# A change to a kernel

A Trainium2 kernel in raw Bass. Each change is traced through the code before it is run; then its result is given, and at the end why.

## The inputs

From the reference program:

~~~python
kernel_name = 'mk_xattn_ffn_d1_seqx_r4_41db5a'
~~~

The reference program's inputs, by name, type and shape:

~~~text
x: float32 [8, 256, 256]
ctx_1024: float32 [8, 120, 256]
mask_SxS2_bk1: bool [256, 120]
mask_BxS2_bf0: bool [8, 120]
L0_xattn_Wq: float32 [256, 256]
L0_xattn_bq: float32 [256]
L0_xattn_Wk: float32 [256, 256]
L0_xattn_bk: float32 [256]
L0_xattn_Wv: float32 [256, 256]
L0_xattn_bv: float32 [256]
L0_xattn_Wo: float32 [256, 256]
L0_xattn_bo: float32 [256]
L0_ffn_router_w: float32 [256, 8]
L0_ffn_router_b: float32 [8]
L0_ffn_expert_w: float32 [8, 256, 256]
L0_ffn_expert_b: float32 [8, 256]
~~~

## The kernel

This version passes the check below. Parts that the changes do not touch are left out, as marked.

~~~python
from contextlib import ExitStack
import concourse.bass as bass
from concourse import mybir
F32 = mybir.dt.float32
F32R = mybir.dt.float32r
BF16 = mybir.dt.bfloat16
U8 = mybir.dt.uint8
U32 = mybir.dt.uint32
I32 = mybir.dt.int32
ALU = mybir.AluOpType
ACT = mybir.ActivationFunctionType
AX_X = mybir.AxisListType.X
P = 128
BIG = float(2 ** 100)
EPS = 1e-5
def xattn_moe_kernel(nc, x, ctx_in, attn_mask, key_mask, Wq, Wk, Wv, Wo, bq_bk, bv, bo,
                     router_w, router_b, expert_w, expert_b, out):
    B, T, D = x.shape
    S = key_mask.shape[0] - 8
    E = router_w.shape[1]
    H = 16
    DK = D // H
    SCALE = 1.0 / float(DK) ** 0.5
    KC = D // P
    TH = T // P
    G = 4
    NQ = H // G
    NP = TH * 2
# ... lines 29 to 48 stand in the diff
            return es.enter_context(nc.sbuf_tensor(name, shape, dt))
        def sem(name):
            return es.enter_context(nc.semaphore(name))
        identf = sb("identf", [P, P])
# ... lines 53 to 58 left out
        mhalf = sb("mhalf", [P, TH])
        w_nat = sb("w_nat", [P, 4, KC, D])
        e_nat = sb("e_nat", [P, E, D])
        eH = sb("eH", [P, KC, E, D], F32R)
        eL = sb("eL", [P, KC, E, D], F32R)
# ... lines 64 to 68 left out
        eb = sb("eb", [E, D])
# ... lines 70 to 73 left out
        xr = sb("xr", [P, NT, CW])
# ... lines 75 to 94 left out
        ou = sb("ou", [P, H // G, T])
        rd = sb("rd", [P, TH, H])
        on = sb("on", [P, TH, D])
# ... lines 98 to 118 stand in the diff
        trin = sb("trin", [P, E, E])
        sbk = sb("sbk", [P, E])
# ... lines 121 to 139 stand in the diff
        lg = sb("lg", [P, TH, E])
        mx8 = sb("mx8", [P, TH, 8])
        ix8 = sb("ix8", [P, TH, 8], U32)
        ixf = sb("ixf", [P, TH])
# ... lines 144 to 151 stand in the diff
        RT = ps[6]
        RTk = RT[:, :].rearrange("p (k t) -> p k t", k=KC)
        TRk = TR[:, :].rearrange("p (k t) -> p k t", k=KC)
        PJk = PJ[:, :].rearrange("p (k t) -> p k t", k=KC)
        OVg = OV[:, :].rearrange("p (g t) -> p g t", g=2)
# ... lines 157 to 182 stand in the diff
            return slice(TH * b, TH * b + TH)
        @block.sync
        def _(sp):
# ... lines 186 to 195 left out
            sp.dma_start(rb_b[:, :], router_b.partition_broadcast(P)).then_inc(s("d_bias"), 16)
            sp.dma_start(eb[:, :], expert_b).then_inc(s("d_bias"), 16)
            sp.dma_start(r_nat[:, :, :], router_w.rearrange("(k p) e -> p k e", p=P)).then_inc(s("d_bias"), 16)
            for b in range(2, B):
# ... lines 200 to 207 stand in the diff
            sp.wait_ge(s("v_eb"), 1)
            sp.dma_start(bias_d.rearrange("n e d -> e n d"), ebs[:, :, :].bitcast(F32)).then_inc(s("d_ebs"), 16)
# ... lines 210 to 233 stand in the diff
            pool.memset(identf[:, :], 0.0).then_inc(c, 1)
# ... lines 235 to 251 left out
            pool.affine_select(out=sel[:, :, :], in_=sel[:, :, :], compare_op=ALU.not_equal, fill=1.0,
                               base=0, pattern=[[-1, M0], [0, S]], channel_multiplier=1).then_inc(c, 1)
            def late_constants():
                n = s("c_late")
                pool.iota(iota8[:, :], pattern=[[1, E]], base=0, channel_multiplier=0,
                          allow_small_or_imprecise_dtypes=True).then_inc(n, 1)
                pool.memset(utri[:, :], 1.0).then_inc(n, 1)
                pool.memset(tri8[:, :, :], 1.0).then_inc(n, 1)
# ... lines 260 to 275 stand in the diff
                                   base=0, pattern=[[1, E], [-1, E]], channel_multiplier=0).then_inc(n, 1)
            def rsqrt1(b):
                pool.wait_ge(s("v_ve1"), b + 1)
                if b >= 1:
                    pool.wait_ge(s("v_xn"), b)
                pool.tensor_tensor(rs1[:, :], ve1[:, :], mhalf[:, :], ALU.pow).then_inc(s("g_r1"), 1)
            def add_bo(b):
                if b == 0:
                    pool.wait_ge(s("d_bias"), 16 * 5)
                pool.wait_ge(s("v_xn"), b + 1)
                pool.tensor_tensor(xr[:, tiles(b), 0:D], xr[:, tiles(b), 0:D], bo_b[:, :].unsqueeze(1).to_broadcast([P, TH, D]),
# ... lines 287 to 301 stand in the diff
                    ap=hb[:, j % HR, C_ID:C_ID + 1].bitcast(U32), axis=0), ob[:, j % HR, :], None,
                    bounds_check=B * T - 1, oob_is_err=False).then_inc(s(f"d_o{j % HR}"), 16)
# ... lines 304 to 306 left out
                pool.tensor_copy(eH[:, k, e0:e0 + 2, :], e_nat[:, e0:e0 + 2, :]).then_inc(s("g_eH"), 1)
# ... lines 308 to 314 left out
            for i in ITER:
                A, C = i + 2, i - 1
                if i == -1:
                    late_constants()
                if A + 1 < B:
                    rsqrt1(A + 1)
# ... lines 321 to 346 stand in the diff
        RTb = RT[:, 0:KC * T // 2].bitcast(BF16).rearrange("p (c t) -> p c t", c=KC)
        @block.tensor
        def _(pe):
            def three(out_ap, l, r):
                n = 0
                for k in range(KC):
                    for a, c in ((l[0], r[0]), (l[0], r[1]), (l[1], r[0])):
                        n += 1
                        t = pe.matmul(out_ap, a(k), c(k), start=(n == 1), stop=(n == 3 * KC))
                return t
            def turn4(bank, src):
                for k in range(KC):
                    for h in range(TH):
                        t = pe.transpose(bank[:, k, h * P:(h + 1) * P], src(h, k), identf[:, :])
                return t
# ... lines 362 to 439 left out
            def c_out_turn(b):
                pe.wait_ge(s("a_ov"), 2 * b + 2)
                for h, bank in enumerate((TR, PJ)):
                    if h == 0:
                        read("v_va", b + 3)
                    else:
                        read("v_x1", b - 1)
                        read("v_qL", b + 2)
                    for g in range(H // G):
                        t = pe.transpose(bank[:, g * P:(g + 1) * P], ou[:, g, h * P:(h + 1) * P], identf[:, :])
                    t.then_inc(s("p_ot"), 1)
            def c_norm_turn(b):
                pe.wait_ge(s("v_on"), TH * (b + 1))
                turn4(TRk, lambda h, k: on[:, h, k * P:(k + 1) * P]).then_inc(s("p_on"), 1)
            def c_project(b):
                pe.wait_ge(s("a_oT"), b + 1)
                if b == 0:
                    pe.wait_ge(s("d_w3"), 16)
                for h in range(TH):
                    t = full(PJk[:, h, :], lambda k: oT[:, k, h * P:(h + 1) * P], lambda k: w_nat[:, 3, k, :])
# ... lines 460 to 477 stand in the diff
            def r_ranks(b):
                pe.wait_ge(s("v_oh"), b + 1)
                if b >= 1:
                    pe.wait_ge(s("v_slot"), b)
# ... lines 482 to 526 stand in the diff
                    if m >= 2:
                        pe.wait_ge(s("v_by"), m - 1)
                    prod = PROD[m % 2].rearrange("p (o d) -> p o d", o=1)
                    pe.matmul(prod, oner[:, :], ebp[:, bass.ds(e, 1), :], start=True, stop=False)
                    for k in range(KC):
                        pe.matmul(prod, bH[:, m % 3, k, :], eH[:, k, bass.ds(e, 1), :], start=False, stop=False)
# ... lines 533 to 557 stand in the diff
            def keep_warm(n):
# ... lines 559 to 569 left out
            for i in ITER:
                A, M, C, R = i + 2, i + 1, i - 1, i - 2
                isA, isM, isS, isC, isR = (0 <= n < B for n in (A, M, i, C, R))
                for f in range(NF):
                    if f == 0:
                        if isS:
                            st(i, 0)
                        if i == -1:
                            mx(M, 0)
                            read("v_va", M)
                            a_keys(A)
# ... lines 581 to 589 stand in the diff
                            mx(M, 0)
                    if f == 3:
# ... lines 592 to 603 stand in the diff
                                pe.wait_ge(s("v_on"), TH * C + 2)
                            read("v_qL", M)
                            a_x_turn(A)
                    if f == 4:
                        if isS:
                            st(i, 1)
                        if i == -1:
# ... lines 611 to 625 stand in the diff
                    if f == 6:
# ... lines 627 to 675 stand in the diff
                    if b or e:
                        act.wait_ge(s("p_pv"), NQ * b + 2 * e - 1 + r // 2)
                    act.activation(pr[:, r, :, :], SC[r][0:S, :], ACT.Exp, scale=SCALE).then_inc(s("a_exp"), 1)
# ... lines 679 to 701 left out
            def gate_exp(b):
                act.wait_ge(s("v_lc"), b + 1)
                act.activation(le[:, :, :], lc[:, :, :], ACT.Exp).then_inc(s("a_le"), 1)
            def norm_high(b):
                act.wait_ge(s("p_on"), b + 1)
                if b >= 1:
                    act.wait_ge(s("p_op"), b)
                act.activation(oT[:, :, :], TR[:, :], ACT.Copy).then_inc(s("a_oT"), 1)
            def hidden_high(b):
                act.wait_ge(s("p_hT"), b + 1)
# ... lines 712 to 734 stand in the diff
                act.activation(kpf[:, :], kp8[:, :], ACT.Copy, scale=-BIG).then_inc(s("a_mk"), 1)
                act.wait_ge(s("a_mk"), 2)
                mask_table(0)
            def mask_table(b):
                act.activation(tT[:, b, :, :], amf[:, :].unsqueeze(1).to_broadcast([P, KC, T]), ACT.Identity,
                               bias=kpf[:, b:b + 1]).then_inc(s("a_tT"), 1)
# ... lines 741 to 770 left out
            for i in ITER:
                A, M, C, R = i + 2, i + 1, i - 1, i - 2
                isA, isM, isS, isC, isR = (0 <= n < B for n in (A, M, i, C, R))
                for f in range(NF):
# ... lines 775 to 788 stand in the diff
                            keys_masked_high(A)
# ... lines 790 to 796 stand in the diff
                        if i == -1:
# ... lines 798 to 803 left out
                    if f == 5:
                        if isR:
                            gate_exp(R)
                        if isC:
                            norm_high(C)
# ... lines 809 to 816 stand in the diff
                            max_copy(M)
# ... lines 818 to 821 left out
                        if A + 1 < B:
# ... lines 823 to 832 stand in the diff
            def link(ins):
                cnt[0] += 1
                ins.then_inc(s("dve"), 1)
                v.wait_ge(s("dve"), cnt[0])
# ... lines 837 to 892 left out
            def route_logits(b):
# ... lines 894 to 903 left out
                link(i)
                link(v.tensor_scalar(ixf[:, :], ix8[:, :, 0], float(E - 1), None, ALU.min))
# ... lines 906 to 936 stand in the diff
                link(v.tensor_tensor(trin[:, :, :], tri8[:, :, :], nblk[:, :].unsqueeze(1).to_broadcast([P, E, E]), ALU.mult))
                link(v.tensor_reduce(sbk[:, :], trin[:, :, :], AX_X, ALU.add))
# ... lines 939 to 953 stand in the diff
                for r in range(NP):
                    v.wait_ge(s("p_mx"), 2 * NP * b + NP * h + r + 1)
# ... lines 956 to 958 left out
            def normalise(b):
# ... lines 960 to 969 left out
            def residual(b):
                v.wait_ge(s("p_op"), b + 1)
                v.wait_ge(s("g_xbo"), b + 1)
                v.tensor_tensor(xr[:, tiles(b), 0:D], xr[:, tiles(b), 0:D], PJk, ALU.add).then_inc(s("v_x1"), 1)
                v.wait_ge(s("v_x1"), b + 1)
                if b >= 1:
                    v.wait_ge(s("g_r2"), b)
# ... lines 977 to 1014 stand in the diff
            ln1_apply(0)
            v.wait_ge(s("d_bqk"), 16)
# ... lines 1017 to 1022 left out
            for i in ITER:
                A, M, C, R = i + 2, i + 1, i - 1, i - 2
                isA, isM, isS, isC, isR = (0 <= n < B for n in (A, M, i, C, R))
                for f in range(NF):
                    if f == 0:
                        if i == -1:
                            maxima(M, 0)
# ... lines 1030 to 1067 stand in the diff
                    if f == 6:
# ... lines 1069 to 1075 stand in the diff
                        if A + 1 < B:
# ... lines 1077 to 1097 stand in the diff
def _layouts(np, inputs):
    i = {n.replace("L0_xattn_", "").replace("L0_ffn_", ""): np.asarray(a) for n, a in inputs.items()}
    D, H = i["Wq"].shape[0], 16
    DK = D // H
# ... lines 1102 to 1104 left out
    B, S = ctx.shape[1:]
# ... lines 1106 to 1132 left out
~~~

## The check

Each version is built for the chip and then run in the instruction-level simulator with its race detector on. The run must end, and the outputs must be finite and agree with the reference within bounds. A version can fail by a data race, a semaphore race, a deadlock, NaN or inf, wrong values, a read of memory that it has not written, or a refusal by the build. The simulator fills memory that was never written with NaN and refuses most reads of bytes that still belong to an earlier tile.

## Change 1, to the kernel above

~~~diff
--- before.py
+++ after.py
@@ -29,20 +29,20 @@
     NF = 8
     NT = B * TH
     M0 = 8
-    SB = B - 2
-    NS = SB * TH
-    NB = NS + E - 1
+    FB = (0, 5, B)
+    NSP = [(FB[p + 1] - FB[p]) * TH for p in range(2)]
+    NBP = [n + E - 1 for n in NSP]
+    NB = sum(NBP)
     EP = E // 2
-    NU = TH * EP
     HR = 8
-    CW = D + 4
-    C_RS, C_NB, C_GATE, C_ID = D, D + 1, D + 2, D + 3
+    CW = 2 * D + 2
+    C_HN, C_GATE, C_ID = D, 2 * D, 2 * D + 1
+    NS = max(NSP)
     CAPR = P + NS * P
     U0 = CAPR // P
-    EARLY = 6
     es = ExitStack()
     bias_d = nc.dram_tensor("expert_bias_parts", [2, E, D], F32).ap()
-    rows_d = nc.dram_tensor("rows_by_expert", [E * CAPR, CW], F32).ap()
+    rows_d = [nc.dram_tensor(f"rows_by_expert_{p}", [E * CAPR, CW], F32).ap() for p in range(2)]
     out_rows = out.rearrange("b t d -> (b t) d")
     with es:
         def sb(name, shape, dt=F32):
@@ -98,21 +98,19 @@
         oT = sb("oT", [P, KC, T])
         st2 = sb("st2", [P, TH, 6])
         mv2 = sb("mv2", [P, TH, 2])
-        rs2 = sb("rs2", [P, TH])
+        rs2 = sb("rs2", [P, NT])
+        nb2 = sb("nb2", [P, NT])
         ve2 = sb("ve2", [P, TH])
-        hn = sb("hn", [P, TH, D])
         hT = sb("hT", [P, KC, T])
-        hH = sb("hH", [P, B - SB, KC, T], F32R)
-        hL = sb("hL", [P, B - SB, KC, T], F32R)
         utri = sb("utri", [P, P], BF16)
         onesb = sb("onesb", [P, P], BF16)
         tri8 = sb("tri8", [P, E, E])
         j128 = sb("j128", [P, E, NS])
-        jblk = sb("jblk", [P, NB])
-        jrow = sb("jrow", [P, NB])
+        jblk = sb("jblk", [P, NBP[0]])
+        jrow = sb("jrow", [P, NBP[0]])
         zer = sb("zer", [P, CW])
         oh = sb("oh", [P, NT, E], BF16)
-        cum = sb("cum", [P, NS + 1, E], BF16)
+        cum = sb("cum", [P, NT + 2, E], BF16)
         tot = sb("tot", [P, E])
         cmpn = sb("cmpn", [P, E, NS])
         nblk = sb("nblk", [P, E])
@@ -121,19 +119,18 @@
         endb = sb("endb", [P, E])
         first = sb("first", [P, E])
         rk = sb("rk", [P, TH, E])
-        slot = sb("slot", [P, NS], U32)
-        done = sb("done", [P, NB, E + 1])
-        mine = sb("mine", [P, NB, E])
-        place = sb("place", [P, NB, E])
-        bef = sb("bef", [P, NB])
+        slot = sb("slot", [P, NT], U32)
+        done = sb("done", [P, NBP[0], E + 1])
+        mine = sb("mine", [P, NBP[0], E])
+        place = sb("place", [P, NBP[0], E])
+        bef = sb("bef", [P, NBP[0]])
         be = sb("be", [P, NB], I32)
         ra = sb("ra", [P, NB], I32)
         hb = sb("hb", [P, HR, CW])
-        hnb = sb("hnb", [P, 2, D])
         ob = e_nat[:, 0:HR, :]
         ebs = sb("ebs", [E, 2, D], F32R)
-        ebp = sb("ebp", [33, E, D], F32R)
-        oner = sb("oner", [33, P], F32R)
+        ebp = sb("ebp", [P, E, D], F32R)
+        oner = sb("oner", [P, P], F32R)
         warm = sb("warm", [P, 512], BF16)
         bH = sb("bH", [P, 3, KC, P], F32R)
         bL = sb("bL", [P, 3, KC, P], F32R)
@@ -144,8 +141,6 @@
         lc = sb("lc", [P, TH, E])
         le = sb("le", [P, TH, E])
         sm = sb("sm", [P, TH])
-        dsp = sb("dsp", [P, 2, TH, E])
-        dT = sb("dT", [E, T])
         ps = [es.enter_context(nc.psum_tensor(f"ps{i}", [P, 512], F32)) for i in range(8)]
         TR, PJ, OV = ps[0], ps[1], ps[7]
         SC = ps[2:6]
@@ -157,26 +152,28 @@
         def tile_row(r):
             return slice(32 * r, 32 * r + 32)
         NCONST = 12
-        NLATE = 13
+        NLATE = 15
         S_ = {}
         def s(name):
             if name not in S_:
                 S_[name] = sem(name)
             return S_[name]
-        for n in ("d_w0 d_w1 d_w2 d_w3 d_e d_bqk d_mk d_bias d_z d_c0 d_c1 d_out d_sc d_ebs d_ebp "
-                  "c_pool c_late c_warm c_dve p_dn v_dn a_T a_dT g_eH g_e a_mk a_kbH a_kbL "
-                  "g_r1 g_r2 p_xT p_q p_k p_v p_st p_pv p_mx p_T p_ot p_on p_op p_hT p_lg p_dT p_bs "
-                  "a_tT a_xT a_qH a_kH a_exp a_oT a_hT a_hH a_hn a_le "
-                  "v_ve1 v_xn v_qL v_kL v_va v_mx v_on v_x1 v_ve2 v_nb v_hL v_lc v_oh v_dsp v_acc "
-                  "a_ov g_xbo p_rk v_slot v_be a_eb v_eb a_hb p_bT a_bH v_bL p_by v_by "
+        for n in ("d_w0 d_w1 d_w2 d_w3 d_e d_bqk d_mk d_bias d_z0 d_z1 d_c0 d_c1 d_sc0 d_sc1 d_ebs d_ebp "
+                  "c_pool c_late c_warm c_dve a_T g_eH g_e a_mk a_kbH a_kbL "
+                  "g_r1 g_r2 p_xT p_q p_k p_v p_st p_pv p_mx p_T p_ot p_on p_op p_hT p_lg "
+                  "a_tT a_xT a_qH a_kH a_exp a_oT a_hT a_hn a_le "
+                  "v_ve1 v_xn v_qL v_kL v_va v_mx v_on v_x1 v_ve2 v_nb v_lc v_oh "
+                  "a_ov g_xbo p_rk v_slot v_be a_eb v_eb p_bT a_bH v_bL p_by v_by "
                   "dve").split() + [f"d_x{b}" for b in range(B)] + [f"d_hb{i}" for i in range(HR)] + [f"d_o{i}" for i in range(HR)]:
             s(n)
         block = es.enter_context(nc.Block())
-        ITER = range(-1, B + 2)
-        UB = [(OV, PJ)[n % 2] for n in range(NU)] + [(OV, PJ, TR)[n % 3] for n in range(NU)]
-        def unit(u):
-            b, n = SB + u // NU, u % NU
-            return b, n // TH, n % TH, UB[u]
+        ITER = range(-1, B)
+        def phase(b):
+            return int(b >= FB[1])
+        def phase_of_block(j):
+            return int(j >= NBP[0])
+        def place_in_cum(t):
+            return t + phase(t // TH)
         TURN = [SC[0][:, 0:D], SC[1][:, 0:D]]
         PROD = [SC[2][:, 0:D], SC[3][:, 0:D]]
         def tiles(b):
@@ -200,8 +197,8 @@
                 load(b)
             sp.dma_start(e_nat[:, :, :], expert_w.rearrange("e (k p) d -> k p e d", p=P)[0]).then_inc(s("d_e"), 16)
             sp.wait_ge(s("c_dve"), 2)
-            sp.dma_start(rows_d.rearrange("(e r) d -> r e d", e=E)[0:P],
-                         zer[:, :].unsqueeze(1).to_broadcast([P, E, CW])).then_inc(s("d_z"), 16)
+            zeros = zer[:, :].unsqueeze(1).to_broadcast([P, E, CW])
+            sp.dma_start(rows_d[0].rearrange("(e r) d -> r e d", e=E)[0:P], zeros).then_inc(s("d_z0"), 16)
             sp.wait_ge(s("g_e"), EP)
             sp.dma_start(e_nat[:, :, :], expert_w.rearrange("e (k p) d -> k p e d", p=P)[1]).then_inc(s("d_e"), 16)
             sp.wait_ge(s("a_eb"), 1)
@@ -210,24 +207,23 @@
             sp.wait_ge(s("d_ebs"), 16)
             sp.wait_ge(s("c_late"), NLATE)
             for n in range(2):
-                sp.dma_start(ebp[32 * n:32 * n + 1, :, :].bitcast(F32), bias_d[n:n + 1]).then_inc(s("d_ebp"), 16)
+                sp.dma_start(ebp[n:n + 1, :, :].bitcast(F32), bias_d[n:n + 1]).then_inc(s("d_ebp"), 16)
+            sp.dma_start(rows_d[1].rearrange("(e r) d -> r e d", e=E)[0:P], zeros).then_inc(s("d_z1"), 16)
             def load_block(j):
+                p = int(j >= NBP[0])
                 if j >= HR:
                     sp.wait_ge(s(f"d_o{j % HR}"), 16 * (j // HR))
                 row = sp.value_load(ra[0:1, j:j + 1], min_val=0, max_val=E * CAPR - P)
-                sp.dma_start(hb[:, j % HR, :], rows_d[bass.ds(row, P), :]).then_inc(s(f"d_hb{j % HR}"), 16)
+                sp.dma_start(hb[:, j % HR, :], rows_d[p][bass.ds(row, P), :]).then_inc(s(f"d_hb{j % HR}"), 16)
             sp.wait_ge(s("g_e"), KC * EP)
-            sp.wait_ge(s("v_be"), 2)
-            sp.wait_ge(s("d_z"), 16)
-            sp.wait_ge(s("d_sc"), 16 * NS)
-            for j in range(NB):
-                load_block(j)
-            for t in range(NS, NT):
-                sp.wait_ge(s("v_dn"), (t // TH - SB) * NU + (EP - 1) * TH + t % TH + 1)
-                sp.dma_start(out[t // TH, (t % TH) * P:(t % TH + 1) * P, :], xr[:, t, 0:D]).then_inc(s("d_out"), 16)
+            for p in range(2):
+                sp.wait_ge(s("v_be"), 2 * p + 1)
+                sp.wait_ge(s(f"d_z{p}"), 16)
+                sp.wait_ge(s(f"d_sc{p}"), 16 * NSP[p])
+                for j in range(NBP[p]):
+                    load_block(NBP[0] * p + j)
             for i in range(HR):
                 sp.wait_ge(s(f"d_o{i}"), 16 * len([j for j in range(NB) if j % HR == i]))
-            sp.wait_ge(s("d_out"), 16 * (NT - NS))
         @block.gpsimd
         def _(pool):
             c = s("c_pool")
@@ -260,16 +256,18 @@
                 pool.memset(onesb[:, :], 1.0).then_inc(n, 1)
                 pool.iota(j128[:, :, :], pattern=[[CAPR, E], [P, NS]], base=P, channel_multiplier=0,
                           allow_small_or_imprecise_dtypes=True).then_inc(n, 1)
-                pool.iota(jrow[:, :], pattern=[[P, NB]], base=0, channel_multiplier=0,
+                pool.iota(jrow[:, :], pattern=[[P, NBP[0]]], base=0, channel_multiplier=0,
                           allow_small_or_imprecise_dtypes=True).then_inc(n, 1)
-                pool.iota(jblk[:, :], pattern=[[1, NB]], base=0, channel_multiplier=0,
+                pool.iota(jblk[:, :], pattern=[[1, NBP[0]]], base=0, channel_multiplier=0,
                           allow_small_or_imprecise_dtypes=True).then_inc(n, 1)
-                pool.iota(cum[:, 0, :], pattern=[[U0, E]], base=1, channel_multiplier=0,
-                          allow_small_or_imprecise_dtypes=True).then_inc(n, 1)
+                for p in range(2):
+                    pool.iota(cum[:, TH * FB[p] + p, :], pattern=[[U0, E]], base=1, channel_multiplier=0,
+                              allow_small_or_imprecise_dtypes=True).then_inc(n, 1)
                 pool.iota(xr[:, :, C_ID].bitcast(I32), pattern=[[P, NT]], base=0, channel_multiplier=1).then_inc(n, 1)
-                pool.memset(oner[:, :].bitcast(F32), 1.0).then_inc(n, 1)
+                pool.memset(oner[:, :].bitcast(F32), 0.0).then_inc(n, 1)
                 pool.memset(ebp[:, :, :].bitcast(F32), 0.0).then_inc(n, 1)
-                pool.wait_ge(n, NLATE - 2)
+                pool.wait_ge(n, NLATE - 3)
+                pool.memset(oner[0:2, :].bitcast(F32), 1.0).then_inc(n, 1)
                 pool.affine_select(out=utri[:, :], in_=utri[:, :], compare_op=ALU.is_gt, fill=0.0,
                                    base=0, pattern=[[1, P]], channel_multiplier=-1).then_inc(n, 1)
                 pool.affine_select(out=tri8[:, :, :], in_=tri8[:, :, :], compare_op=ALU.is_gt, fill=0.0,
@@ -287,15 +285,16 @@
                                    ALU.add).then_inc(s("g_xbo"), 1)
             def rsqrt2(b):
                 pool.wait_ge(s("v_ve2"), b + 1)
-                pool.tensor_tensor(xr[:, tiles(b), C_RS], ve2[:, :], mhalf[:, :], ALU.pow).then_inc(s("g_r2"), 1)
+                pool.tensor_tensor(rs2[:, tiles(b)], ve2[:, :], mhalf[:, :], ALU.pow).then_inc(s("g_r2"), 1)
             def scatter(b):
-                if b == 0:
-                    pool.wait_ge(s("d_z"), 16)
+                p = phase(b)
+                if b == FB[p]:
+                    pool.wait_ge(s(f"d_z{p}"), 16)
                     pool.wait_ge(s("c_late"), NLATE)
                 pool.wait_ge(s("v_slot"), b + 1)
                 for t in range(TH * b, TH * b + TH):
-                    pool.indirect_dma_start(rows_d, bass.IndirectOffsetOnAxis(ap=slot[:, t:t + 1], axis=0),
-                                            xr[:, t, :], None).then_inc(s("d_sc"), 16)
+                    pool.indirect_dma_start(rows_d[p], bass.IndirectOffsetOnAxis(ap=slot[:, t:t + 1], axis=0),
+                                            xr[:, t, :], None).then_inc(s(f"d_sc{p}"), 16)
             def store_block(j):
                 pool.wait_ge(s("v_by"), j + 1)
                 pool.indirect_dma_start(out_rows, bass.IndirectOffsetOnAxis(
@@ -321,26 +320,21 @@
                     add_bo(A + 1)
                 for n in {-1: [0, 1], 0: [2, 3], 1: [4], 2: [5], 3: [6], 4: [7]}.get(i, []):
                     split_experts(n)
-                if i == B:
-                    for j in range(EARLY):
-                        store_block(j)
-                if 0 <= i - 2 < SB:
+                if 0 <= i - 2:
                     scatter(i - 2)
                 if 0 <= C < B:
                     rsqrt2(C)
-            for j in range(EARLY, NB):
+            store_block(0)
+            store_block(1)
+            rsqrt2(B - 1)
+            for j in range(2, 6):
                 store_block(j)
-        STEPS = {B: [[], [0], [1], [2], [3, 4], [5], [6, 7], [8]],
-                 B + 1: [[9, 10], [11], [12], [13], [14, 15], [16], [17, 18], [19, 20]]}
-        DENSE = {B: [[], [], [], [], [], [], [], [0]],
-                 B + 1: [[], [1], [2], [3], [4], [5], [6], [7]]}
-        SUMS = {B + 1: [[0], [], [1], [2], [3], [4], [5], [6]]}
-        LOADS = {B: [[], [0, 1], [2], [3, 4], [5], [6], [7, 8], [9, 10]],
-                 B + 1: [[11], [12, 13], [14], [15, 16], [17], [18], [], []]}
-        def at(table, i, f):
-            return table[i][f] if i in table else []
-        def left(table, n):
-            return range(max(sum(table[B + 1], [])) + 1, n)
+            scatter(B - 2)
+            for j in range(6, 9):
+                store_block(j)
+            scatter(B - 1)
+            for j in range(9, NB):
+                store_block(j)
         RT_LG = RT[:, 256:256 + TH * E].rearrange("p (h e) -> p h e", h=TH)
         RT_RK = RT[:, 272:272 + TH * E].rearrange("p (h e) -> p h e", h=TH)
         RT_TOT = RT[:, 288:288 + E]
@@ -460,18 +454,16 @@
                 t.then_inc(s("p_op"), 1)
             def c_hidden_turn(b):
                 pe.wait_ge(s("a_hn"), b + 1)
-                turn4(TRk, lambda h, k: hn[:, h, k * P:(k + 1) * P]).then_inc(s("p_hT"), 1)
+                turn4(TRk, lambda h, k: xr[:, TH * b + h, C_HN + k * P:C_HN + (k + 1) * P]).then_inc(s("p_hT"), 1)
             def c_logits(b):
                 pe.wait_ge(s("a_hT"), b + 1)
                 if b == 0:
                     pe.wait_ge(s("d_bias"), 16 * 5)
                 if b >= 1:
                     pe.wait_ge(s("v_lc"), b)
-                    pe.wait_ge(s("v_slot"), min(b, SB))
-                if b == SB:
+                    pe.wait_ge(s("v_slot"), b)
+                if b == FB[1]:
                     pe.wait_ge(s("v_be"), 2)
-                if b > SB:
-                    pe.wait_ge(s("v_acc"), b - SB)
                 for h in range(TH):
                     t = full(RT_LG[:, h, :], lambda k: hT[:, k, h * P:(h + 1) * P], lambda k: r_nat[:, k, :])
                 t.then_inc(s("p_lg"), 1)
@@ -482,45 +474,31 @@
                 for h in range(TH):
                     t = TH * b + h
                     pe.matmul(RT_RK[:, h, :], utri[:, :], oh[:, t, :], start=True, stop=False)
-                    m = pe.matmul(RT_RK[:, h, :], onesb[:, :], cum[:, t, :], start=False, stop=True)
-                if b == SB - 1:
-                    m = pe.matmul(RT_TOT, onesb[:, :], cum[:, NS, :], start=True, stop=True)
+                    m = pe.matmul(RT_RK[:, h, :], onesb[:, :], cum[:, place_in_cum(t), :], start=False, stop=True)
+                if b + 1 in FB:
+                    m = pe.matmul(RT_TOT, onesb[:, :], cum[:, place_in_cum(t) + 1, :], start=True, stop=True)
                 m.then_inc(s("p_rk"), 1)
-            def r_gates_turn(b):
-                pe.wait_ge(s("v_dsp"), b - SB + 1)
-                if b > SB:
-                    pe.wait_ge(s("v_acc"), b - SB)
-                for h in range(TH):
-                    t = pe.transpose(RT[0:E, h * P:(h + 1) * P], dsp[:, b % 2, h, :], identf[:, :])
-                t.then_inc(s("p_dT"), 1)
-            def r_bias(b):
-                pe.wait_ge(s("a_dT"), b - SB + 1)
-                for h in range(TH):
-                    t = pe.matmul(RTk[:, h, :], dT[:, h * P:(h + 1) * P], eb[:, :], start=True, stop=True)
-                t.then_inc(s("p_bs"), 1)
             experts = {}
-            def load_experts(js):
-                for j in js:
-                    if j == 0:
-                        pe.wait_ge(s("v_be"), 1)
-                    if j < NB:
-                        experts[j] = pe.value_load(be[0:1, j:j + 1], min_val=0, max_val=E - 1)
             def block_step(j):
                 if j < NB:
-                    pe.wait_ge(s("a_hb"), j + 1)
+                    if j in (0, NBP[0]):
+                        pe.wait_ge(s("v_be"), 2 * phase_of_block(j) + 2)
+                    experts[j] = pe.value_load(be[0:1, j:j + 1], min_val=0, max_val=E - 1)
+                    pe.wait_ge(s(f"d_hb{j % HR}"), 16 * (j // HR + 1))
                     if j == 0:
                         pe.wait_ge(s("v_mx"), 2 * NP * B)
+                        pe.wait_ge(s("a_exp"), 2 * NP * B)
                     if j >= 2:
                         pe.wait_ge(s("v_bL"), j - 1)
                     for k in range(KC):
-                        t = pe.transpose(TURN[j % 2][:, k * P:(k + 1) * P], hnb[:, j % 2, k * P:(k + 1) * P], identf[:, :])
+                        t = pe.transpose(TURN[j % 2][:, k * P:(k + 1) * P],
+                                         hb[:, j % HR, C_HN + k * P:C_HN + (k + 1) * P], identf[:, :])
                     t.then_inc(s("p_bT"), 1)
                 if j >= 2:
                     m = j - 2
                     e = experts.pop(m)
                     pe.wait_ge(s("v_bL"), m + 1)
                     if m == 0:
-                        pe.wait_ge(s("a_exp"), 2 * NQ * B)
                         pe.wait_ge(s("d_ebp"), 32)
                         pe.wait_ge(s("c_late"), NLATE)
                         pe.wait_ge(s("g_e"), KC * EP)
@@ -533,25 +511,6 @@
                         pe.matmul(prod, bH[:, m % 3, k, :], eL[:, k, bass.ds(e, 1), :], start=False, stop=False)
                         t = pe.matmul(prod, bL[:, m % 3, k, :], eH[:, k, bass.ds(e, 1), :], start=False, stop=(k == KC - 1))
                     t.then_inc(s("p_by"), 1)
-            def dense_unit(u):
-                b, p, h, bank = unit(u)
-                if u == 0:
-                    pe.wait_ge(s("g_e"), KC * EP)
-                if u % NU == 0:
-                    pe.wait_ge(s("v_hL"), b - SB + 1)
-                if u == 0:
-                    pe.wait_ge(s("a_ov"), 2 * B)
-                if bank is PJ:
-                    pe.wait_ge(s("v_x1"), B)
-                if bank is TR:
-                    pe.wait_ge(s("v_hL"), B - SB)
-                before = [w for w in range(u) if UB[w] is bank]
-                if before:
-                    pe.wait_ge(s("v_dn"), before[-1] + 1)
-                hi, lo = hH[:, b - SB, :, :], hL[:, b - SB, :, :]
-                three(bank[:, :].rearrange("p (e d) -> p e d", e=2),
-                      (lambda k: hi[:, k, h * P:(h + 1) * P], lambda k: lo[:, k, h * P:(h + 1) * P]),
-                      (lambda k: eH[:, k, 2 * p:2 * p + 2, :], lambda k: eL[:, k, 2 * p:2 * p + 2, :])).then_inc(s("p_dn"), 1)
             def read(name, b, per=1):
                 if 0 <= b < B:
                     pe.wait_ge(s(name), per * (b + 1))
@@ -581,9 +540,7 @@
                     if f == 1:
                         if isA and i >= 0:
                             a_values(A)
-                        if R == SB - 1:
-                            c_hidden_turn(R)
-                        elif isC:
+                        if isC:
                             c_out_turn(C)
                     if f == 2:
                         if isM and i >= 0:
@@ -592,12 +549,8 @@
                         if isS:
                             pv(i, 0)
                             pv(i, 1)
-                        if R == SB - 1:
-                            c_logits(R)
-                            c_out_turn(C)
-                        elif isR:
-                            if isC:
-                                pe.wait_ge(s("v_on"), TH * C + 1)
+                        if isR:
+                            pe.wait_ge(s("v_on"), TH * C + 1)
                             c_hidden_turn(R)
                         if isA:
                             if isC:
@@ -611,15 +564,11 @@
                             mx(M, 1)
                             a_values(A)
                     if f == 5:
-                        if R == SB - 1:
-                            r_ranks(R)
                         if isC:
                             if isR:
                                 pe.wait_ge(s("a_hT"), R + 1)
-                                if R >= SB:
-                                    pe.wait_ge(s("v_hL"), R - SB + 1)
                             c_norm_turn(C)
-                        if isR and R != SB - 1:
+                        if isR:
                             c_logits(R)
                         if isA:
                             a_queries(A)
@@ -627,49 +576,50 @@
                         if isM and i >= 0:
                             mx(M, 1)
                     if f == 7:
-                        if isR and R < SB - 1:
+                        if isR:
                             r_ranks(R)
-                        if isR and R >= SB:
-                            r_gates_turn(R)
                         if isS:
                             pv(i, 2)
                             pv(i, 3)
                         if isC:
                             read("v_qL", A)
                             c_project(C)
-                        if isR and R >= SB:
-                            r_bias(R)
                         if isM:
-                            if R < SB:
-                                read("v_slot", R)
+                            read("v_slot", R)
                             turn_max(M)
                         if A + 1 < B:
                             read("v_va", A)
                             a_keys(A + 1)
-                    for u in at(DENSE, i, f):
-                        dense_unit(u)
-                    load_experts(at(LOADS, i, f))
-                    for j in at(STEPS, i, f):
-                        block_step(j)
-            for j in left(STEPS, NB + 2):
+            c_out_turn(B - 1)
+            block_step(0)
+            block_step(1)
+            c_norm_turn(B - 1)
+            block_step(2)
+            c_project(B - 1)
+            block_step(3)
+            c_hidden_turn(B - 2)
+            block_step(4)
+            c_logits(B - 2)
+            block_step(5)
+            block_step(6)
+            pe.wait_ge(s("a_hT"), B - 1)
+            c_hidden_turn(B - 1)
+            r_ranks(B - 2)
+            block_step(7)
+            c_logits(B - 1)
+            block_step(8)
+            block_step(9)
+            block_step(10)
+            r_ranks(B - 1)
+            for j in range(11, NB + 2):
                 block_step(j)
-            for u in left(DENSE, 2 * NU):
-                dense_unit(u)
         @block.scalar
         def _(act):
-            def block_part(j):
-                if j < NB:
-                    act.wait_ge(s(f"d_hb{j % HR}"), 16 * (j // HR + 1))
-                    if j >= 2:
-                        act.wait_ge(s("p_bT"), j - 1)
-                    act.activation(hnb[:, j % 2, :], hb[:, j % HR, 0:D], ACT.Identity, scale=hb[:, j % HR, C_RS:C_RS + 1],
-                                   bias=hb[:, j % HR, C_NB:C_NB + 1]).then_inc(s("a_hb"), 1)
-                if 1 <= j <= NB:
-                    m = j - 1
-                    act.wait_ge(s("p_bT"), m + 1)
-                    if m >= 3:
-                        act.wait_ge(s("p_by"), m - 2)
-                    act.activation(bH[:, m % 3, :, :], TURN[m % 2], ACT.Copy).then_inc(s("a_bH"), 1)
+            def block_high(m):
+                act.wait_ge(s("p_bT"), m + 1)
+                if m >= 3:
+                    act.wait_ge(s("p_by"), m - 2)
+                act.activation(bH[:, m % 3, :, :], TURN[m % 2], ACT.Copy).then_inc(s("a_bH"), 1)
             def exp(b, e):
                 for r in range(NP):
                     act.wait_ge(s("p_st"), 2 * NP * b + NP * e + r + 1)
@@ -712,23 +662,16 @@
                 if b >= 1:
                     act.wait_ge(s("p_lg"), b)
                 act.activation(hT[:, :, :], TR[:, :], ACT.Copy).then_inc(s("a_hT"), 1)
-                if b >= SB:
-                    act.activation(hH[:, b - SB, :, :], TR[:, :], ACT.Copy).then_inc(s("a_hH"), 1)
             def max_copy(b):
                 act.wait_ge(s("p_T"), b + 1)
                 act.activation(tT[0:M0, b, :, :], RTb[0:M0], ACT.Copy).then_inc(s("a_T"), 1)
             def hidden(b):
                 act.wait_ge(s("v_nb"), b + 1)
-                if b >= 1:
-                    act.wait_ge(s("p_hT"), b)
                 for h in range(TH):
                     t = TH * b + h
-                    a = act.activation(hn[:, h, :], xr[:, t, 0:D], ACT.Identity, scale=xr[:, t, C_RS:C_RS + 1],
-                                       bias=xr[:, t, C_NB:C_NB + 1])
+                    a = act.activation(xr[:, t, C_HN:C_HN + D], xr[:, t, 0:D], ACT.Identity, scale=rs2[:, t:t + 1],
+                                       bias=nb2[:, t:t + 1])
                 a.then_inc(s("a_hn"), 1)
-            def gates_copy(b):
-                act.wait_ge(s("p_dT"), b - SB + 1)
-                act.activation(dT[:, :], RT[0:E, 0:T], ACT.Copy).then_inc(s("a_dT"), 1)
             def masks():
                 act.wait_ge(s("d_mk"), 32)
                 act.activation(amf[:, :], am8[:, :], ACT.Copy, scale=-BIG).then_inc(s("a_mk"), 1)
@@ -775,14 +718,10 @@
                     if f == 0:
                         if i == -1:
                             keys_high(A)
-                        if R == SB - 1:
-                            hidden(R)
                         if isS:
                             exp(i, 0)
                     if f == 1:
-                        if R == SB - 1:
-                            hidden_high(R)
-                        elif isR:
+                        if isR:
                             hidden(R)
                     if f == 2:
                         if isA and i >= 0:
@@ -790,7 +729,7 @@
                     if f == 3:
                         if isS:
                             out_copy(i, 0)
-                        if isR and R != SB - 1:
+                        if isR:
                             hidden_high(R)
                         if isA:
                             x_high(A)
@@ -809,8 +748,6 @@
                         if isA:
                             queries_high(A)
                     if f == 7:
-                        if isR and R >= SB:
-                            gates_copy(R)
                         if isS:
                             out_copy(i, 1)
                         if i == -1:
@@ -823,10 +760,24 @@
                             keys_high(A + 1)
                         if i == 0:
                             split_expert_bias()
-                    for j in at(STEPS, i, f):
-                        block_part(j)
-            for j in left(STEPS, NB + 3):
-                block_part(j)
+            block_high(0)
+            block_high(1)
+            norm_high(B - 1)
+            hidden(B - 2)
+            block_high(2)
+            block_high(3)
+            hidden_high(B - 2)
+            block_high(4)
+            hidden(B - 1)
+            block_high(5)
+            gate_exp(B - 2)
+            block_high(6)
+            hidden_high(B - 1)
+            block_high(7)
+            block_high(8)
+            gate_exp(B - 1)
+            for j in range(9, NB):
+                block_high(j)
         @block.vector
         def _(v):
             cnt = [0]
@@ -906,31 +857,26 @@
             def route_choice(b):
                 for h in range(TH):
                     i = v.tensor_scalar(oh[:, TH * b + h, :], iota8[:, :], ixf[:, h:h + 1], None, ALU.is_equal)
-                if b < SB:
-                    link(i)
-                    for h in range(TH):
-                        t = TH * b + h
-                        i = v.tensor_tensor(cum[:, t + 1, :], cum[:, t, :], oh[:, t, :], ALU.add)
-                        if h == 0:
-                            link(i)
+                link(i)
+                for h in range(TH):
+                    t = TH * b + h
+                    c = place_in_cum(t)
+                    i = v.tensor_tensor(cum[:, c + 1, :], cum[:, c, :], oh[:, t, :], ALU.add)
+                    if h == 0:
+                        link(i)
                 i.then_inc(s("v_oh"), 1)
                 v.wait_ge(s("a_le"), b + 1)
                 link(v.tensor_reduce(sm[:, :], le[:, :, :], AX_X, ALU.add))
-                i = v.reciprocal(xr[:, tiles(b), C_GATE], sm[:, :])
-                if b >= SB:
-                    link(i)
-                    for h in range(TH):
-                        i = v.tensor_scalar(dsp[:, b % 2, h, :], oh[:, TH * b + h, :],
-                                            xr[:, TH * b + h, C_GATE:C_GATE + 1], None, ALU.mult)
-                    i.then_inc(s("v_dsp"), 1)
+                v.reciprocal(xr[:, tiles(b), C_GATE], sm[:, :])
             def slots(b):
                 v.wait_ge(s("p_rk"), b + 1)
                 link(v.tensor_tensor(rk[:, :, :], RT_RK, oh[:, tiles(b), :], ALU.mult))
                 v.tensor_reduce(slot[:, tiles(b)], rk[:, :, :], AX_X, ALU.max).then_inc(s("v_slot"), 1)
-            def add_bias(b):
-                v.wait_ge(s("p_bs"), b - SB + 1)
-                v.tensor_tensor(xr[:, tiles(b), 0:D], xr[:, tiles(b), 0:D], RTk, ALU.add).then_inc(s("v_acc"), 1)
-            def blocks():
+            def blocks(p):
+                n, j0 = NBP[p], NBP[0] * p
+                if p == 0:
+                    v.wait_ge(s("a_T"), B)
+                dn, mn, pl = done[:, 0:n, :], mine[:, 0:n, :], place[:, 0:n, :]
                 link(v.tensor_copy(tot[:, :], RT_TOT))
                 link(v.tensor_tensor(cmpn[:, :, :], tot[:, :].unsqueeze(2).to_broadcast([P, E, NS]), j128[:, :, :], ALU.is_gt))
                 link(v.tensor_reduce(nblk[:, :], cmpn[:, :, :], AX_X, ALU.add))
@@ -939,15 +885,15 @@
                 link(v.tensor_tensor(endb[:, :], sbk[:, :], nblk[:, :], ALU.add))
                 v.scalar_tensor_tensor(out=first[:, :], in0=endb[:, :], scalar=-float(P), in1=tot[:, :],
                                        op0=ALU.mult, op1=ALU.add)
-                link(v.tensor_tensor(done[:, :, 1:E + 1], endb[:, :].unsqueeze(1).to_broadcast([P, NB, E]),
-                                     jblk[:, :].unsqueeze(2).to_broadcast([P, NB, E]), ALU.is_le))
-                v.tensor_tensor(mine[:, :, :], done[:, :, 0:E], done[:, :, 1:E + 1], ALU.subtract)
-                link(v.tensor_tensor(place[:, :, :], first[:, :].unsqueeze(1).to_broadcast([P, NB, E]),
-                                     jrow[:, :].unsqueeze(2).to_broadcast([P, NB, E]), ALU.add))
-                link(v.tensor_tensor(place[:, :, :], place[:, :, :], mine[:, :, :], ALU.mult))
-                v.tensor_reduce(ra[:, :], place[:, :, :], AX_X, ALU.max).then_inc(s("v_be"), 1)
-                link(v.tensor_reduce(bef[:, :], done[:, :, 1:E + 1], AX_X, ALU.add))
-                v.tensor_scalar(be[:, :], bef[:, :], float(E - 1), None, ALU.min).then_inc(s("v_be"), 1)
+                link(v.tensor_tensor(dn[:, :, 1:E + 1], endb[:, :].unsqueeze(1).to_broadcast([P, n, E]),
+                                     jblk[:, 0:n].unsqueeze(2).to_broadcast([P, n, E]), ALU.is_le))
+                v.tensor_tensor(mn, dn[:, :, 0:E], dn[:, :, 1:E + 1], ALU.subtract)
+                link(v.tensor_tensor(pl, first[:, :].unsqueeze(1).to_broadcast([P, n, E]),
+                                     jrow[:, 0:n].unsqueeze(2).to_broadcast([P, n, E]), ALU.add))
+                link(v.tensor_tensor(pl, pl, mn, ALU.mult))
+                v.tensor_reduce(ra[:, j0:j0 + n], pl, AX_X, ALU.max).then_inc(s("v_be"), 1)
+                link(v.tensor_reduce(bef[:, 0:n], dn[:, :, 1:E + 1], AX_X, ALU.add))
+                v.tensor_scalar(be[:, j0:j0 + n], bef[:, 0:n], float(E - 1), None, ALU.min).then_inc(s("v_be"), 1)
             def maxima(b, h):
                 if h == 0 and b >= 2:
                     v.wait_ge(s("p_T"), b - 1)
@@ -977,38 +923,25 @@
                 ln_stats(lambda h: xr[:, TH * b + h, 0:D], st2, mv2, ve2, "v_ve2")
             def hidden_offset(b):
                 v.wait_ge(s("g_r2"), b + 1)
-                v.scalar_tensor_tensor(out=xr[:, tiles(b), C_NB], in0=mv2[:, :, 0], scalar=-1.0,
-                                       in1=xr[:, tiles(b), C_RS], op0=ALU.mult, op1=ALU.mult).then_inc(s("v_nb"), 1)
-            def hidden_low(b):
-                v.wait_ge(s("a_hH"), b - SB + 1)
-                v.tensor_tensor(hL[:, b - SB, :, :], TRk, hH[:, b - SB, :, :].bitcast(F32), ALU.subtract).then_inc(s("v_hL"), 1)
-            def block_part(j):
-                if 1 <= j <= NB:
-                    m = j - 1
-                    v.wait_ge(s("a_bH"), m + 1)
-                    if m >= 3:
-                        v.wait_ge(s("p_by"), m - 2)
-                    v.tensor_tensor(bL[:, m % 3, :, :], TURN[m % 2].rearrange("p (k t) -> p k t", k=KC),
-                                    bH[:, m % 3, :, :].bitcast(F32), ALU.subtract).then_inc(s("v_bL"), 1)
-                if j >= 3:
-                    m = j - 3
-                    v.wait_ge(s("p_by"), m + 1)
-                    if m >= HR:
-                        v.wait_ge(s(f"d_o{m % HR}"), 16 * (m // HR))
-                    v.scalar_tensor_tensor(out=ob[:, m % HR, :], in0=PROD[m % 2], scalar=hb[:, m % HR, C_GATE:C_GATE + 1],
-                                           in1=hb[:, m % HR, 0:D], op0=ALU.mult, op1=ALU.add).then_inc(s("v_by"), 1)
-            def dense_part(u):
-                b, p, h, bank = unit(u)
-                v.wait_ge(s("v_dsp"), b - SB + 1)
-                v.wait_ge(s("p_dn"), u + 1)
-                for e in range(2):
-                    i = v.scalar_tensor_tensor(out=xr[:, TH * b + h, 0:D], in0=bank[:, e * D:(e + 1) * D],
-                                               scalar=dsp[:, b % 2, h, 2 * p + e:2 * p + e + 1],
-                                               in1=xr[:, TH * b + h, 0:D], op0=ALU.mult, op1=ALU.add)
-                    if e == 0:
-                        link(i)
-                i.then_inc(s("v_dn"), 1)
-                v.wait_ge(s("v_dn"), u + 1)
+                v.scalar_tensor_tensor(out=nb2[:, tiles(b)], in0=mv2[:, :, 0], scalar=-1.0, in1=rs2[:, tiles(b)],
+                                       op0=ALU.mult, op1=ALU.mult).then_inc(s("v_nb"), 1)
+            def block_low(m):
+                v.wait_ge(s("a_bH"), m + 1)
+                if m >= 3:
+                    v.wait_ge(s("p_by"), m - 2)
+                v.tensor_tensor(bL[:, m % 3, :, :], TURN[m % 2].rearrange("p (k t) -> p k t", k=KC),
+                                bH[:, m % 3, :, :].bitcast(F32), ALU.subtract).then_inc(s("v_bL"), 1)
+            def block_out(m):
+                v.wait_ge(s("p_by"), m + 1)
+                if m >= HR:
+                    v.wait_ge(s(f"d_o{m % HR}"), 16 * (m // HR))
+                v.scalar_tensor_tensor(out=ob[:, m % HR, :], in0=PROD[m % 2], scalar=hb[:, m % HR, C_GATE:C_GATE + 1],
+                                       in1=hb[:, m % HR, 0:D], op0=ALU.mult, op1=ALU.add).then_inc(s("v_by"), 1)
+            def block_step(j):
+                if j < NB:
+                    block_low(j)
+                if j >= 2:
+                    block_out(j - 2)
             ln1_stats(0)
             v.wait_ge(s("c_pool"), NCONST)
             v.tensor_reduce(ind[:, :], ind8[:, :].rearrange("p (r e) -> p e r", e=2), AX_X, ALU.add).then_inc(s("c_dve"), 1)
@@ -1030,38 +963,30 @@
                             keys_low(A)
                         if isR:
                             hidden_offset(R)
+                        if i == B - 1:
+                            blocks(0)
                     if f == 1:
                         if isA and i >= 0:
                             values(A)
-                        if isC and R != SB - 1:
+                        if isC:
                             normalise(C)
                     if f == 2:
                         if isM and i >= 0:
                             maxima(M, 0)
-                    if f == 3:
-                        if R == SB - 1:
-                            route_logits(R)
-                            normalise(C)
-                            route_choice(R)
                     if f == 4:
                         if i == -1:
                             maxima(M, 1)
                             values(A)
-                        if isR and R >= SB:
-                            hidden_low(R)
                         if A + 1 < B:
                             ln1_stats(A + 1)
                     if f == 5:
-                        if R == SB - 1:
-                            slots(R)
-                            blocks()
-                        elif isR:
+                        if isR:
                             if R == 0:
                                 v.wait_ge(s("c_late"), NLATE)
                             route_logits(R)
                         if A + 1 < B:
                             ln1_apply(A + 1)
-                        if isR and R != SB - 1:
+                        if isR:
                             route_choice(R)
                         if isA:
                             queries_low(A)
@@ -1069,7 +994,7 @@
                         if isM and i >= 0:
                             maxima(M, 1)
                     if f == 7:
-                        if isR and R < SB - 1:
+                        if isR:
                             slots(R)
                         if isC:
                             residual(C)
@@ -1077,21 +1002,34 @@
                             keys_low(A + 1)
                         if isM:
                             empty_rows(M)
-                        if isR and R >= SB:
-                            add_bias(R)
-                            v.wait_ge(s("v_acc"), R - SB + 1)
                         if i == 0:
                             v.wait_ge(s("a_eb"), 1)
                             v.tensor_tensor(ebs[:, 1, :], eb[:, :], ebs[:, 0, :].bitcast(F32),
                                             ALU.subtract).then_inc(s("v_eb"), 1)
-                    for u in at(SUMS, i, f):
-                        dense_part(u)
-                    for j in at(STEPS, i, f):
-                        block_part(j)
-            for j in left(STEPS, NB + 3):
-                block_part(j)
-            for u in left(SUMS, 2 * NU):
-                dense_part(u)
+            hidden_offset(B - 2)
+            normalise(B - 1)
+            block_step(0)
+            block_step(1)
+            block_step(2)
+            residual(B - 1)
+            block_step(3)
+            block_step(4)
+            hidden_offset(B - 1)
+            route_logits(B - 2)
+            block_step(5)
+            route_choice(B - 2)
+            block_step(6)
+            slots(B - 2)
+            block_step(7)
+            route_logits(B - 1)
+            block_step(8)
+            route_choice(B - 1)
+            block_step(9)
+            block_step(10)
+            slots(B - 1)
+            blocks(1)
+            for j in range(11, NB + 2):
+                block_step(j)
 _OUTS = [((8, 256, 256), 'float32')]
 def _tiles(a):
     return a.reshape(a.shape[0] // P, P, -1).transpose(1, 0, 2)
~~~

### Trace

1. Hunks in order.
- Constants: FB=(0,5,8), NSP=[10,6], NBP=[17,13], NB=30, NS=10, CW=514, CAPR=1408, U0=11. `rows_d` becomes two DRAM tensors.
- Buffers: `rs2`/`nb2` hold NT columns; `hn`, `hH`, `hL`, `hnb`, `dsp` and `dT` go. `cum` has 18 rows. `ebp`/`oner` grow to 128 partitions.
- Semaphores: `d_z0/1` and `d_sc0/1` are new; NLATE is 15. ITER ends at i=7.
- Sync: a second zero fill, loads in two phases. Pool: second `cum` seed, `oner` rows, `rsqrt2`, `scatter`, hand-ordered tail.
- PE, ACT and DVE: dense path removed, special cases for R==SB-1 removed, hand-ordered tails over `TR`, `PJ`, `RT`, `SC`. `blocks(p)` runs twice.

2. Space. `xr` grows 16256 B per partition, `hb` 8128 and `zer` 1016. `hn` (2048), `hH`+`hL` (8192), `hnb` (2048) and `dT` (1024) leave, so growth is about 12 KiB. Several allocations are left out, so the total cannot be formed. The visible large ones (`xr` 32896, `eH`/`eL` 16384 each, `hb` 16448, `w_nat`, `e_nat` and `ebp` 8192 each) stay far below the roughly 208 KiB that the Trainium skill's SBUF page gives.

3. NLATE. Increments before the wait: iota8, utri, tri8, onesb, j128, jrow, jblk, two cum seeds, ID, oner, ebp = 12 = NLATE-3. Then `oner[0:2]`, utri and tri8 make 15. The ones-memset over the zeroed `oner` is ordered by `pool.wait_ge(n, NLATE - 3)`.

4. Bias product. Rows 0 and 1 of `ebp` get the two bias parts; the other rows are zero on both operands. PE waits `d_ebp` 32 and `c_late` 15 before m=0. Contracting 128 rows gives high plus low.

5. Ranks. Seeds sit at `cum[0]` and `cum[11]`. Phase 0 tiles 0..9 read cum 0..9 and write up to 10; TOT at b=4 reads `cum[10]`. Tiles 10..15 read 11..16 and write up to 17; TOT at b=7 reads `cum[17]`, the last row. Seed 11e+1 over 128 partitions gives 1408e+128, matching the base of `j128`. Values stay below 256, so BF16 is exact. With 10 tiles the block count is at most 10+7=17; with 6, 13.

6. Block rows. The last block of an expert starts at tot-128. A first block reaches back at most into that expert's 128 zeroed rows. An unused block has `mine` all zero, so `ra`=0, again zeroed rows. The setup of `zer` and of `done` column 0 is left out.

7. Is TOT read safely while PE uses RT? After `r_ranks(4)` at i=6, `turn_max(7)` writes the same bank once `v_slot` reaches 5. `blocks(0)` on DVE at i=7 could meet it. `v.wait_ge(s("a_T"), B)` needs `max_copy(7)`, which follows `p_T` 8, so both PE's write and ACT's read have finished. Transposes clear bits, not data, and TOT at column 288 lies past their 256 columns. The next write, `c_logits(5)`, waits `v_be` 2. In the second phase `slots(7)` has waited `p_rk` 8, and no printed later RT writer exists.

8. Scatter contents. Columns 0:D come from `residual`, C_HN from ACT `hidden`, GATE from DVE, ID from the iota. Is C_HN ordered before the scatter? `v_slot` follows `p_rk`, `v_oh`, `p_lg`, `a_hT`, `p_hT` and `a_hn`. GATE's reciprocal precedes `slots`; the later linked multiply separates it from the `v_slot` increment on the strict-FIFO DVE. Each tile has its own C_HN bytes, so dropping the `p_hT` wait in `hidden` exposes no reuse.

9. LN2 scalars. `rs2` is written by Pool and read by DVE after `g_r2`; ACT reads both scalars after `v_nb`, which follows that wait. `residual(7)` overwrites `mv2` only after its own wait for `v_x1` 8, an increment on a DVE add behind `hidden_offset(6)`, which heads the DVE tail; `ve2` is covered by `g_r2` 7.

10. PSUM in the tail. `block_step(0)` waits `v_mx` 64 and `a_exp` 64 (8 per batch) before writing SC. TURN reuse waits `v_bL` j-1, and bL itself waited `a_bH`, so both readers are done. PROD reuse waits `v_by` m-1. TR: `c_project(7)` waits `a_oT` 8 before `c_hidden_turn(6)`; `wait_ge(s("a_hT"), B - 1)` precedes `c_hidden_turn(7)`. PJ: `c_out_turn(7)` waits `v_x1` 7, and `c_norm_turn(7)` waits `v_on` 16 before `c_project`. RT: `c_logits(7)` waits `v_lc` 7 and `v_slot` 7; `r_ranks(7)` waits `v_oh` 8. No overlap remains there.

11. Can the tails block each other? PE step 2 needs `v_bL` 1 only, reached by DVE step 0. `residual(7)` needs `p_op` 8, from PE after step 2, which needs ACT `norm_high(7)`, placed after high 1. DVE step 3 then meets PE step 3. PE's `c_hidden_turn(6)` needs `a_hn` 7, given before high 2. PE step 4 needs `v_bL` 3 and `v_by` 1, both from DVE step 2. `hidden_offset(7)` needs `g_r2` 8; Pool reaches it after stores 0 and 1, needing `v_by` 2 from DVE step 3.

12. Later half. `route_choice(6)` needs `a_le` 7: ACT `gate_exp(6)` follows high 5, and DVE low 5 precedes it. `slots(6)` needs `r_ranks(6)`, behind PE step 6 and `c_hidden_turn(7)`; the latter's `a_hn` 8 comes after high 4 and `hidden_offset(7)`. ACT high 7 waits behind `hidden_high(7)`, whose `p_hT` 8 is already issued before PE step 7. `c_logits(7)` needs `v_slot` 7, from before DVE step 7. `gate_exp(7)` follows high 8, matching DVE step 8. Every wait points backwards.

13. Loads and stores. Load 8 waits store 0; load 14 waits store 6, after `scatter(6)` (`v_slot` 7). `scatter(7)` waits `v_slot` 8, after DVE step 10, and stores 6..8 before it need `v_by` 9, given by step 10. Load 17 needs `d_sc1` 96, `v_be` 3, `d_z1` and store 9 (step 11). No cycle. `hb` slots are reloaded only after the store's completion, which follows PE's and DVE's reads through `v_by`. `blocks(1)` writes `ra`/`be` columns 17..29, disjoint from the first 17 still being loaded.

14. Loop at i=7. `c_hidden_turn(5)` waits `v_on` 13 from `normalise(6)`; with R at most 5, C is at most 6, so dropping the `isC` test asks for nothing absent. `scatter(5)` waits `d_z1`, whose DMA depends only on early events (`c_late`, `v_eb`, `d_ebs`).

15. Weighing. No printed fault was found. The riskiest new access is `blocks(0)` reading RT_TOT beside `turn_max(7)`, closed by `v.wait_ge(s("a_T"), B)`. Left open are unseen allocations, the `zer`/`done` setup, and the register demand of 30 `value_load` calls per engine, on which the Trainium skill does not say. The forecast is a pass.

Verdict before the run: it passes the check (chance of passing: 80 in 100).

### Result

The version passed the check. It also gave the right result on a Trainium2 chip.

## Why change 1 passed

A near version failed with a data race:

~~~text
PsumBankConflict: PSUM bank conflict (core 0): DVE READ(ps6) and the earlier PE WRITE(ps6) both use PSUM bank 6, partitions 0-31, and nothing orders them: the earlier instruction is PE instruction #1013 and engine DVE is only synchronized with PE instructions through #1009.
Prior Instruction I-2211 :  PE Matmult out=[dt.bfloat16@ps6_set+384:[[1024, 8], [1, 128]]] in=[dt.bfloat16@identb_set:[[128, 128], [1, 128]], dt.bfloat16@nm_set+56:[[64, 128], [1, 8]]] start_tensor_calc=True stop_tensor_calc=True is_transpose=True tile_size=(128, 32) tile_position=(0, 0)  update:S[p_T]++1
[cut]
~~~

From that version to this one:

~~~diff
--- before.py
+++ after.py
@@ -159,5 +159,5 @@
                 S_[name] = sem(name)
             return S_[name]
-        for n in ("d_w0 d_w1 d_w2 d_w3 d_e d_bqk d_mk d_bias d_z0 d_z1 d_c0 d_c1 d_sc d_ebs d_ebp "
+        for n in ("d_w0 d_w1 d_w2 d_w3 d_e d_bqk d_mk d_bias d_z0 d_z1 d_c0 d_c1 d_sc0 d_sc1 d_ebs d_ebp "
                   "c_pool c_late c_warm c_dve a_T g_eH g_e a_mk a_kbH a_kbL "
                   "g_r1 g_r2 p_xT p_q p_k p_v p_st p_pv p_mx p_T p_ot p_on p_op p_hT p_lg "
@@ -220,5 +220,5 @@
                 sp.wait_ge(s("v_be"), 2 * p + 1)
                 sp.wait_ge(s(f"d_z{p}"), 16)
-                sp.wait_ge(s("d_sc"), 16 * TH * FB[p + 1])
+                sp.wait_ge(s(f"d_sc{p}"), 16 * NSP[p])
                 for j in range(NBP[p]):
                     load_block(NBP[0] * p + j)
@@ -295,5 +295,5 @@
                 for t in range(TH * b, TH * b + TH):
                     pool.indirect_dma_start(rows_d[p], bass.IndirectOffsetOnAxis(ap=slot[:, t:t + 1], axis=0),
-                                            xr[:, t, :], None).then_inc(s("d_sc"), 16)
+                                            xr[:, t, :], None).then_inc(s(f"d_sc{p}"), 16)
             def store_block(j):
                 pool.wait_ge(s("v_by"), j + 1)
@@ -875,4 +875,6 @@
             def blocks(p):
                 n, j0 = NBP[p], NBP[0] * p
+                if p == 0:
+                    v.wait_ge(s("a_T"), B)
                 dn, mn, pl = done[:, 0:n, :], mine[:, 0:n, :], place[:, 0:n, :]
                 link(v.tensor_copy(tot[:, :], RT_TOT))
~~~

The easiest place to break was `link(v.tensor_copy(tot[:, :], RT_TOT))` in `blocks(0)`, at the head of i=7. `RT` is `ps[6]`. At i=6 PE issues `r_ranks(4)`, which writes RT_TOT, and then `turn_max(7)`, which transposes into the same bank. DVE's printed waits there reach `p_rk` 5 in `slots(4)` and `p_op` 6 in `residual(5)`; PE issues both increments before those transposes.

`v.wait_ge(s("a_T"), B)` closes this. The eighth `a_T` comes from `max_copy(7)`, which waits `p_T` 8, so both PE's writes and ACT's read of the bank have finished. The next writer, `c_logits(5)`, waits `v_be` 2.

The near version lacks that wait in `blocks`. Its other differing lines use one `d_sc` where this version has `d_sc0` and `d_sc1`; they order DMAs and touch no PSUM access. Its message names a DVE read of ps6 against a PE transpose with `update:S[p_T]++1`, and says DVE was synchronized only through #1009 while the write was #1013. The DVE instruction itself is cut off, but the wait whose addition removes the fault stands directly before the RT_TOT copy, the only PSUM read in `blocks`.

The rule is stated by the Trainium skill's PSUM page and applied by the message: two engines may not use one bank and quadrant unordered. Disjoint columns do not help: the message's output starts at bf16 element 384, fp32 column 192, while RT_TOT starts at 288. That page reports such collisions as a hardware error on trn2; the near version on a chip is not run.

The trace in hindsight. Step 7 decided it: it asked about `turn_max(7)` against RT_TOT and closed it with the `a_T` wait, the line the near version lacks.

Step 11 is false in "PE step 2 needs `v_bL` 1 only": `block_step(2)` also waits `d_hb2` 16, `d_ebp` 32, `c_late` 15 and `g_e` KC * EP = 8. None of these makes a cycle. Step 14's list for `d_z1` is incomplete: the SP queue also waits `c_dve` 2, `g_e` EP and `a_eb` 1 before that DMA, and the passing run shows that none of them closes a cycle.

Steps 2 and 6 rested partly on left-out allocations and on the left-out setup of `zer` and `done`. The build and the right result on the simulator and the chip settle space, that setup and the 30 `value_load` calls on each of two engines, for this version and these inputs.

To carry over. When a change moves a VectorE read of a PSUM result to a later point, list every TensorE write and ScalarE read or write of that bank issued in between, even at other columns, and find the wait that covers their completion.
